# A change to a kernel

A Trainium2 kernel in Tile for eight cores. Each change is traced through the code before it is run; then its result is given, and at the end why.

## The kernel

This version passes the check below. Parts that the changes do not touch are left out, as marked.

~~~python
import numpy as np
import ml_dtypes
from concourse import mybir
from concourse.replica_groups import get_dma_mask_from_physical, logical_to_physical_core_id, CoreAddress
BF = mybir.dt.bfloat16
F32 = mybir.dt.float32
I32 = mybir.dt.int32
ALU = mybir.AluOpType
ACT = mybir.ActivationFunctionType
AX = mybir.AxisListType
ET = mybir.EngineType
B, N, H, S, NH, HD, MLP = 4, 128, 128, 77, 16, 8, 512
G = J = 4
EPS = 1e-6
SCALE = HD ** -0.5
LIM = (80.0 / SCALE) ** 2
LIM_QK = LIM ** 0.5
LIM_QC, LIM_KC = 512.0, 100.0
assert LIM_QC * LIM_KC <= LIM * 1.0001
BETA2 = 16.0
def input_shard_spec():
    s = ("core_a", "core_b", "hbm")
    return {"x": (s, None, None), "cond_1024": (s, None), "ctx_1024": (s, None, None)}
LAT = {"pe": 200, "act": 200, "dve": 150, "pool": 90, "dma": 0}
UNITS = {"s": 2, "m": 4}
# ... lines 26 to 28 left out
    def __init__(self, kind):
        self.uses, self.phys, self.kind, self.first = 0, None, kind, None
class Plan:
    def __init__(self):
        self.ops, self.wr, self.rd, self.given = [], {}, {}, {}
    def bank(self, kind="m"):
        return Bank(kind)
    def input(self, key, t):
        self.given[key] = t
    def add(self, alts, fn, r=(), w=(), banks=(), tail=0, name=""):
        o = Op()
        o.alts, o.fn, o.banks, o.tail, o.name = alts, fn, list(banks), tail, name
        o.deps, o.succ, o.fresh, o.t0 = set(), [], [], 0
        for b in o.banks:
            if b.uses == 0:
                o.fresh.append(b)
                b.first = o
            else:
                o.deps.add(b.first)
            b.uses += 1
        for k in r:
            if k in self.wr:
                o.deps |= set(self.wr[k])
            else:
                o.t0 = max(o.t0, self.given[k])
            self.rd.setdefault(k, []).append(o)
        for k in w:
            o.deps |= set(self.rd.get(k, [])) | set(self.wr.get(k, []))
            self.wr[k], self.rd[k] = [o], []
        o.deps.discard(o)
        for d in o.deps:
            d.succ.append(o)
        self.ops.append(o)
        return o
    def solve(self, window, act_cost, spread):
        for o in reversed(self.ops):
            e, c = min(o.alts, key=lambda a: a[1])
            o.rank = c + max([s.rank + LAT[e] for s in o.succ] + [o.tail * spread])
        free = {"pe": 0.0, "act": 0.0, "dve": 0.0, "pool": 0.0}
        unit_free = {k: [0.0] * n for k, n in UNITS.items()}
        in_use = {k: [False] * n for k, n in UNITS.items()}
        uses, left, order = {}, {o: len(o.deps) for o in self.ops}, []
        ready = [o for o in self.ops if not o.deps]
        while ready:
# ... lines 73 to 110 left out
            for n in o.succ:
                left[n] -= 1
                if left[n] == 0:
                    ready.append(n)
        assert len(order) == len(self.ops)
        order.sort(key=lambda o: o.start)
        return max(o.end for o in order), order
    def best(self):
        tries = [(w, a, s) for w in (0, 40, 100, 200) for a in (-100, 0, 100, 200) for s in (0, 500, 1000, 1500, 2000, 3000)]
        t = min(tries, key=lambda t: self.solve(*t)[0])
        return self.solve(*t)[1]
class Direct:
    def __init__(self, run, units):
        self.run, self.units, self.n = run, units, {k: 0 for k in units}
    def bank(self, kind="m"):
        b = Bank(kind)
        b.phys = self.units[kind][self.n[kind] % len(self.units[kind])]
        self.n[kind] += 1
        return b
    def add(self, alts, fn, r=(), w=(), banks=(), tail=0, name=""):
        self.run(alts[0][0], fn, banks)
def kernel(tc, ins, outs):
    nc = tc.nc
    W = {k[len("L0_xcond_"):]: v for k, v in ins.items() if k.startswith("L0_xcond_")}
    cst_dram = nc.inline_tensor(np.eye(128, dtype=np.float32).astype(ml_dtypes.bfloat16), name="cst_table")
    hb_dram = nc.inline_tensor(np.kron(np.eye(NH), np.ones((HD, HD))).astype(ml_dtypes.bfloat16), name="head_table")
    with (
        tc.sbuf_pool(name="w", bufs=1) as wp,
        tc.psum_pool(name="ps", bufs=1) as ps,
    ):
        gath = wp.tile([128, 8, 4 * H], BF, name="gath")
        with tc.collective(replica_groups=[list(range(8))], shared_outs=[gath[:]], sems=B) as cc:
            body(tc, nc, outs[0], ins, W, cst_dram, hb_dram, wp, ps, gath, cc)
def dve_c(n, k=65):
    return n / 0.96 + k
def act_c(n, k=51):
    return n / 1.2 + k
def body(tc, nc, out, ins, W, cst_dram, hb_dram, wp, ps, gath, cc):
    pe, dve, act, pool = nc.tensor, nc.vector, nc.scalar, nc.gpsimd
    act.preload_act_table_set("natural_log_exp_and_others")
    E = {"pe": pe, "dve": dve, "act": act, "pool": pool}
    unit_tiles = {"s": [ps.tile([128, 1024], F32, name=f"pair{i}") for i in range(UNITS["s"])],
                  "m": [ps.tile([128, 512], F32, name=f"bank{i}") for i in range(UNITS["m"])]}
    def tl(shape, dt, name):
        return wp.tile(shape, dt, name=name)
    def mm(o, l, r, start=True, stop=True):
        pe.matmul(o, lhsT=l, rhs=r, start=start, stop=stop, skip_group_check=True)
    x = tl([128, B, H], BF, "x")
    cnd = tl([B, H], BF, "cnd")
    ctx = tl([S, B, H], BF, "ctx")
    cst = tl([128, 128], BF, "cst")
    hb = tl([128, 128], BF, "hb")
    wmod = tl([128, 6 * H], BF, "wmod")
    wqkv = tl([128, 3 * H], BF, "wqkv")
    wkvc = tl([128, 2 * H], BF, "wkvc")
    wproj = tl([128, H], BF, "wproj")
    wqc = tl([128, H], BF, "wqc")
    wcp = tl([128, H], BF, "wcp")
    w1 = tl([128, MLP], BF, "w1")
    w2 = tl([128, 4, H], BF, "w2")
    brow = {}
    e0 = tl([128, 128], BF, "e0")
# ... lines 173 to 175 left out
        brow[k] = tl([128, n], BF, k)
# ... lines 177 to 184 left out
    okt = tl([128, B + 1], F32, "okt")
# ... lines 186 to 188 left out
    dve.memset(mhalf[:], -0.5)
    def bsl(k, a=0, n=128):
        return brow[k][:, a:a + n]
    def bias_load(eng, k):
        eng.dma_start(out=brow[k][0:1, :], in_=W[k][:].unsqueeze(0))
    xs = [ins["x"][b].rearrange("(p q) h -> q p h", q=4) for b in range(B)]
    nc.sync.dma_start(out=x[:, 0], in_=xs[0])
    act.dma_start(out=cnd[:], in_=ins["cond_1024"][:, :])
    nc.sync.dma_start(out=wmod[:], in_=W["W_mod"][:, :])
    act.dma_start(out=cst[:], in_=cst_dram[:, :])
    nc.sync.dma_start(out=x[:, 1], in_=xs[1])
    act.dma_start(out=wqkv[:], in_=W["W_qkv"][:, :])
    nc.sync.dma_start(out=x[:, 2], in_=xs[2])
    act.dma_start(out=x[:, 3], in_=xs[3])
    nc.sync.dma_start(out=hb[:], in_=hb_dram[:, :])
    nc.sync.dma_start(out=ctx[:], in_=ins["ctx_1024"].rearrange("b s h -> s b h"))
    nc.sync.dma_start(out=wkvc[:], in_=W["W_kvc"][:, :])
    nc.sync.dma_start(out=wproj[:], in_=W["W_proj"][:, :])
    bias_load(pool, "b_mod")
    bias_load(pool, "b_qkv")
    nc.sync.dma_start(out=wqc[:], in_=W["W_qc"][:, :])
# ... lines 210 to 215 left out
    bias_load(nc.sync, "b_mlp2")
    nc.sync.dma_start(out=w1[:], in_=W["W_mlp1"][:, :])
    bias_load(nc.sync, "b_mlp1")
    ident = cst[:, :]
    wkm_t = tl([128, J * 136], BF, "wkm")
    wkcm_t = tl([128, J * 136], BF, "wkcm")
    vp = tl([128, B, NH, HD + 1], BF, "vp")
    vcp = tl([S, B, NH, HD + 1], BF, "vcp")
    rows = tl([128, 2 * B + 1, H], BF, "rows")
    pool.memset(wkm_t[:], 0.0)
    pool.memset(wkcm_t[:], 0.0)
    pool.memset(vp[:], 1.0)
    pool.memset(vcp[:], 1.0)
    pool.memset(rows[:], 0.0)
    wkm = wkm_t[:, 0:512].rearrange("p (j c) -> p j c", j=J)
    wkcm = wkcm_t[:, 0:512].rearrange("p (j c) -> p j c", j=J)
    def masked_fill(t, src):
        dst = t[:].rearrange("p (j r) -> p j r", j=J)[:, :, 0:128].rearrange("p j (g r) -> p j g r", g=G)[:, :, :, 0:HD]
        return lambda e, _: E[e].tensor_copy(dst, src.rearrange("p (g j d) -> p j g d", g=G, j=J))
    ex = tl([128, B], F32, "ex")
    cT = tl([128, B], BF, "cT")
    cTr = tl([128, B, 128], BF, "cTr")
    mod = tl([128, 4, B], F32, "mod")
    xh = tl([128, B, H], BF, "xh")
    xnT = tl([128, B, N], BF, "xnT")
    qT = tl([128, B, N], BF, "qT")
    km = tl([128, B, J, N], BF, "km")
    ch = tl([S, B, H], BF, "ch")
    ctxT = tl([128, B, S], BF, "ctxT")
    kcm = tl([128, J, B, S], BF, "kcm")
    gates = tl([128, 2, B, H], BF, "gates")
    wpg = tl([128, B, H], BF, "wpg")
    w2g = tl([128, B, 4, H], BF, "w2g")
    vbs = tl([128, 2], BF, "vbs")
    pt = tl([128, 2, B, G, J * 128], BF, "pt")
    rec = tl([128, 2, B, NH], F32, "rec")
    on = tl([128, 2, B, NH, HD], BF, "on")
    oT = tl([128, 2, B, N], BF, "oT")
    x1 = tl([128, B, H], F32, "x1")
    x2 = tl([128, B, H], F32, "x2")
    xh2 = tl([128, 2, B, H], BF, "xh2")
    xt2 = tl([128, B, N], BF, "xt2")
    qc = tl([128, B, N], BF, "qc")
# ... lines 259 to 261 left out
    mv = tl([128, 4, B, 2], F32, "mv")
    rs = tl([128, 4, B], F32, "rs")
    ve = tl([128, 4, B], F32, "ve")
    nm = tl([128, 4, B], F32, "nm")
    sq = tl([128, B, 2, N], BF, "sq")
    skc = tl([128, B, S], BF, "skc")
    gm = tl([128, 128], F32, "gm")
    lam = tl([128, 1], F32, "lam")
    bq = tl([128, 128], BF, "bq")
    junk = tl([128, 64], BF, "junk")
# ... lines 272 to 276 left out
    def f32(bk, *shape):
        n = int(np.prod(shape))
        v = unit_tiles[bk.kind][bk.phys][:, 0:n]
        if len(shape) == 2:
            v = v.rearrange("p (a b) -> p a b", a=shape[0])
        return v
    def bf(bk, *shape):
        n = int(np.prod(shape))
        v = unit_tiles[bk.kind][bk.phys][:].bitcast(BF)[:, 0:n]
        if len(shape) == 2:
            v = v.rearrange("p (a b) -> p a b", a=shape[0])
        return v
    def copy(e, o, i):
        (act.copy if e == "act" else E[e].tensor_copy)(o, i)
    def flexc(n):
        return [("dve", dve_c(n)), ("act", act_c(n))]
    P128 = 75
    def lnorm_stats(p, i, b, src, key, P=128):
        p.add([("dve", 202)], lambda e, _: dve.bn_stats(out=st[0:P, i, b, 0:6], in_=src), r=[key], w=[("st", i, b)], name=f"st{i}{b}")
        p.add([("dve", 78)], lambda e, _: dve.bn_aggr(out=mv[0:P, i, b], in_=st[0:P, i, b]), r=[("st", i, b)], w=[("mv", i, b)])
    def rstd_act(p, i, bs, P=128):
        a, b = bs[0], bs[-1] + 1
# ... lines 299 to 302 left out
    def rstd_pool(p, i, b):
        p.add([("pool", 505)], lambda e, _: pool.tensor_tensor(out=rs[:, i, b:b + 1], in0=mv[:, i, b, 1:2], in1=mhalf[:], op=ALU.pow),
              r=[("mv", i, b)], w=[("rs", i, b)], name=f"pow{i}{b}")
    def normalize(p, alts, i, b, o, src, skey, okey, P=128):
        if any(e == "pool" for e, _ in alts):
            p.add([("pool", 100)], lambda e, _: pool.tensor_scalar(out=nm[0:P, i, b:b + 1], in0=mv[0:P, i, b, 0:1], scalar1=-1.0, scalar2=1.0,
                                                                   op0=ALU.mult, op1=ALU.mult), r=[("mv", i, b)], w=[("nm", i, b)])
        def f(e, _):
            if e == "pool":
                pool.tensor_scalar(out=o, in0=src, scalar1=nm[0:P, i, b:b + 1], scalar2=rs[0:P, i, b:b + 1], op0=ALU.add, op1=ALU.mult)
            else:
                dve.tensor_scalar(out=o, in0=src, scalar1=mv[0:P, i, b, 0:1], scalar2=rs[0:P, i, b:b + 1], op0=ALU.subtract, op1=ALU.mult)
        p.add(alts, f, r=[skey, ("mv", i, b), ("rs", i, b)] + ([("nm", i, b)] if len(alts) > 1 else []), w=[okey], name=f"norm{i}{b}")
    def modulation(p):
# ... lines 317 to 324 left out
        def f(e, bk):
            mps = f32(bk[0], 4, B)
            for i, ch_ in enumerate((0, 1, 3, 4)):
                mm(mps[:, i], wmod[:, ch_ * H:(ch_ + 1) * H], cT[:], stop=False)
                if ch_ in (1, 4):
                    mm(mps[:, i], e0[:], ones[:, 0:B], start=False, stop=False)
                mm(mps[:, i], bsl("b_mod", ch_ * H), e0[:, 0:1].to_broadcast([128, B]), start=False)
        p.add([("pe", 300)], f, r=["cT", "wmod", "b_mod"], w=["mps"], banks=[m])
        p.add([("dve", 85)], lambda e, bk: dve.tensor_copy(mod[:], f32(bk[0], 4, B)), r=["mps"], w=["mod"], banks=[m], name="mod")
    def transpose_to(p, src, skey, okey, evac, alts, r=(), name=""):
        k = p.bank()
        p.add([("pe", P128)], lambda e, bk: pe.transpose(bf(bk[0], 128), src, ident), r=[skey, "cst"], w=[okey + ("ps",)], banks=[k],
              name="T" + name)
        p.add(alts, lambda e, bk: evac(e, bf(bk[0], 128)), r=[okey + ("ps",)] + list(r), w=[okey], banks=[k], name="tev" + name)
    def affine(e, o, i, s, t):
        if e == "act":
            act.activation(o, i, ACT.Identity, scale=s, bias=t)
        else:
            E[e].tensor_scalar(out=o, in0=i, scalar1=s, scalar2=t, op0=ALU.mult, op1=ALU.add)
    def keep(e, o, i, ok):
        if e == "act":
            act.activation(o, i, ACT.Copy, scale=ok)
        else:
            dve.tensor_scalar(out=o, in0=i, scalar1=ok, scalar2=None, op0=ALU.mult)
    def queries(p, b):
        k = p.bank()
        def fq(e, bk):
            mm(f32(bk[0], 256)[:, 0:128], wqkv[:, 0:H], xnT[:, b], stop=False)
            mm(f32(bk[0], 256)[:, 0:128], bsl("b_qkv"), e0[:], start=False)
            mm(f32(bk[0], 256)[:, 128:256], wqkv[:, H:2 * H], xnT[:, b])
        p.add([("pe", 3 * P128)], fq, r=[("xnT", b), "wqkv", "b_qkv"], w=[("qps", b)], banks=[k])
        return k
    def front(p, b):
        normalize(p, [("dve", 223)], 0, b, xh[:, b], x[:, b], ("x", 0, b), ("xh", b))
        transpose_to(p, xh[:, b], ("xh", b), ("xnT", b), lambda e, i: affine(e, xnT[:, b], i, mod[:, 1, b:b + 1], mod[:, 0, b:b + 1]),
                     [("dve", 252), ("act", 343)], r=["mod"], name=f"x{b}")
        k = p.bank()
        def fk(e, bk):
            for j in range(J):
                mm(f32(bk[0], J, 128)[:, j], wkm[:, j], xnT[:, b])
        p.add([("pe", 4 * P128)], fk, r=[("xnT", b), "wkm"], w=[("kps", b)], banks=[k])
        p.add(flexc(512), lambda e, bk: copy(e, km[:, b], f32(bk[0], J, 128)), r=[("kps", b)], w=[("km", b)], banks=[k], name=f"km{b}")
        q = queries(p, b)
        p.add([("act", act_c(256))], lambda e, bk: act.activation(sq[:, b].rearrange("p a n -> p (a n)"), f32(bk[0], 256), ACT.Square),
              r=[("qps", b)], w=[("sq", b)], banks=[q], name=f"sq{b}")
        n = p.bank()
        def fn(e, bk):
            for a in range(2):
                mm(f32(bk[0], 512)[:, 16 * a:16 * a + 16], sq[:, b, a], hb[:, 0:128:HD])
        p.add([("pe", 60)], fn, r=[("sq", b), "hb"], w=[("nps", b)], banks=[n])
        p.add([("dve", 165)], lambda e, bk: dve.tensor_scalar(out=junk[:, 0:32], in0=f32(bk[0], 512)[:, 0:32], scalar1=LIM_QK, scalar2=0.0,
                                                             op0=ALU.is_gt, op1=ALU.add, accum_out=viol[:, b:b + 1]),
              r=[("nps", b)], w=[("viol", b)], banks=[n])
        p.add([("pe", 30)], lambda e, bk: mm(f32(bk[0], 512)[:, 64:65], ones[:], viol[:, b:b + 1]), r=[("viol", b)], w=[("tot", b)], banks=[n])
# ... lines 379 to 386 left out
    def front_again(p, b):
        q = queries(p, b)
        p.add([("dve", 0)], lambda e, bk: copy(e, qT[:, b], f32(bk[0], 128)), banks=[q])
    def front_v(p, b):
        v = p.bank()
        p.add([("pe", P128)], lambda e, bk: mm(f32(bk[0], 128), xnT[:, b], wqkv[:, 2 * H:3 * H]), r=[("xnT", b), "wqkv"], w=[("vps", b)], banks=[v])
        p.add(flexc(128), lambda e, bk: copy(e, vp[:, b, :, 0:HD], f32(bk[0], NH, HD)), r=[("vps", b)], w=[("vp", b)], banks=[v], name=f"vp{b}")
    def scores(p, i, b, q, keys, nk, rk, safe, scale=SCALE):
        ss = [p.bank("s") for _ in range(2)]
        for half in range(2):
            gs = (2 * half, 2 * half + 1)
            def f(e, bk, gs=gs):
                for j in range(J):
                    for n, g in enumerate(gs):
                        r = slice(32 * g, 32 * g + 32)
                        mm(f32(bk[0], 1024)[0:nk, n * 512 + j * 128:n * 512 + (j + 1) * 128], keys(j)[r], q[r], start=j == 0, stop=j == J - 1)
            p.add([("pe", 4 * P128 + 160)], f, r=rk, w=[("S", i, b, half)], banks=[ss[half]], name=f"S{i}{b}{half}")
        if safe:
            for g in range(G):
                r = slice(32 * g, 32 * g + 32)
                k = p.bank()
                def f(e, bk, r=r, g=g):
                    fp = f32(bk[0], J, 128)
                    for j in range(J):
                        mm(fp[:, j, 0:nk], q[r], keys(j)[r])
                    dve.tensor_reduce(out=ngm[:, g], in_=fp[:, :, 0:nk], axis=AX.X, op=ALU.max, negate=True)
                p.add([("pe", 0)], f, banks=[k])
            def f(e, bk):
                dve.tensor_tensor(out=dg[:], in0=ident.unsqueeze(1).to_broadcast([128, NH, 128]),
                                  in1=ngm[:].rearrange("p g j -> p (g j)").unsqueeze(2).to_broadcast([128, NH, 128]), op=ALU.mult)
                for g in range(G):
                    mm(f32(bk[g // 2], 1024)[0:nk, (g % 2) * 512:(g % 2 + 1) * 512], ones[:, 0:nk],
                       dg[:, 4 * g:4 * g + 4].rearrange("p j n -> p (j n)"), start=False)
            p.add([("dve", 0)], f, banks=ss)
        for half in range(2):
            def f(e, bk, half=half):
                act.activation(pt[0:nk, i, b, 2 * half:2 * half + 2].rearrange("p g n -> p (g n)"), f32(bk[0], 1024)[0:nk, :], ACT.Exp,
                               scale=scale[0:nk, :] if not isinstance(scale, float) else scale)
            p.add([("act", act_c(1024) + (0 if isinstance(scale, float) else 93))], f, r=[("S", i, b, half)] + ([] if isinstance(scale, float) else [("ok", b)]),
                  w=[("pt", i, b, half)], banks=[ss[half]], name=f"exp{i}{b}{half}")
    def values(p, i, b, v, nk, vk):
        o = p.bank()
        for half in range(2):
            def f(e, bk, half=half):
                op = f32(bk[0], NH, HD + 1)
                for h in range(8 * half, 8 * half + 8):
                    mm(op[:, h], pt[0:nk, i, b, h // 4, (h % 4) * 128:(h % 4 + 1) * 128], v[:, h])
            p.add([("pe", 220)], f, r=[("pt", i, b, half), vk], w=[("O", i, b, half)], banks=[o], name=f"PV{i}{b}{half}")
        ok = [("O", i, b, half) for half in range(2)]
        p.add([("dve", 165)], lambda e, bk: dve.reciprocal(rec[:, i, b], f32(bk[0], NH, HD + 1)[:, :, HD]), r=ok, w=[("rec", i, b)], banks=[o],
              name=f"rec{i}{b}")
        p.add([("dve", 202)], lambda e, bk: dve.tensor_tensor(out=on[:, i, b], in0=f32(bk[0], NH, HD + 1)[:, :, 0:HD],
                                                              in1=rec[:, i, b].unsqueeze(2).to_broadcast([128, NH, HD]), op=ALU.mult),
              r=ok + [("rec", i, b)], w=[("on", i, b)], banks=[o], name=f"on{i}{b}")
        transpose_to(p, on[:, i, b].rearrange("p h d -> p (h d)"), ("on", i, b), ("oT", i, b), lambda e, t: copy(e, oT[:, i, b], t),
                     [("dve", 131), ("act", 158)], name=f"o{i}{b}")
    def residual(p, n, b, o, prev, pkey, pairs, bias, rk):
        k = p.bank()
        def f(e, bk):
            pp = f32(bk[0], 128)
            mm(pp, e0[:], bias, stop=False)
            for i, (l, w) in enumerate(pairs):
                mm(pp, l, w, start=False, stop=i == len(pairs) - 1)
        p.add([("pe", (len(pairs) + 1) * P128)], f, r=rk, w=[("rp", n, b)], banks=[k], name=f"proj{n}{b}")
        p.add([("dve", 202)], lambda e, bk: dve.tensor_tensor(out=o, in0=f32(bk[0], 128), in1=prev, op=ALU.add),
              r=[("rp", n, b), pkey], w=[("x", n, b)], banks=[k], name=f"add{n}{b}", tail=(B - 1 - b) if n == 3 else 0)
    def self_scores(p, b, safe=False):
        scores(p, 0, b, qT[:, b], lambda j: km[:, b, j], N, [("qT", b), ("km", b)], safe, SCALE if safe or b else okt[:, 0:1])
    def self_out(p, b):
        values(p, 0, b, vp[:, b], N, ("vp", b))
        residual(p, 1, b, x1[:, b], x[:, b], ("x", 0, b), [(oT[:, 0, b], wpg[:, b])], rows[:, b], [("oT", 0, b), "wpg", "rows_a"])
    def ln2(p, i, b, src, key):
        lnorm_stats(p, i, b, src, key)
        rstd_pool(p, i, b)
        normalize(p, [("dve", 256), ("pool", 425)], i, b, xh2[:, i - 2, b], src, key, ("xh2", i, b))
    def cross_scores(p, b, safe=False):
        ln2(p, 2, b, x1[:, b], ("x", 1, b))
        transpose_to(p, xh2[:, 0, b], ("xh2", 2, b), ("xt2", b), lambda e, t: copy(e, xt2[:, b], t), [("dve", 131), ("act", 158)], name=f"l2{b}")
        k = p.bank()
        def f(e, bk):
            mm(f32(bk[0], 128), bsl("b_qc"), e0[:], stop=False)
            mm(f32(bk[0], 128), wqc[:], xt2[:, b], start=False)
        p.add([("pe", 2 * P128)], f, r=[("xt2", b), "wqc", "b_qc"], w=[("qcp", b)], banks=[k])
        p.add(flexc(128), lambda e, bk: copy(e, qc[:, b], f32(bk[0], 128)), r=[("qcp", b)], w=[("qc", b)], banks=[k], name=f"qc{b}")
        scores(p, 1, b, qc[:, b], lambda j: kcm[:, j, b], S, [("qc", b), "kcm"], safe)
    def cross_out(p, b):
        values(p, 1, b, vcp[:, b], S, "vcp")
        residual(p, 2, b, x2[:, b], x1[:, b], ("x", 1, b), [(oT[:, 1, b], wcp[:])], rows[:, 2 * B], [("oT", 1, b), "wcp", "rows_c"])
    def mlp(p, b):
        ln2(p, 3, b, x2[:, b], ("x", 2, b))
        transpose_to(p, xh2[:, 1, b], ("xh2", 3, b), ("xt3", b), lambda e, t: affine(e, xt3[:, b], t, mod[:, 3, b:b + 1], mod[:, 2, b:b + 1]),
                     [("dve", 252), ("act", 343)], name=f"l3{b}")
        k = p.bank()
        def f(e, bk):
            for c in range(4):
                mm(f32(bk[0], 4, 128)[:, c], bsl("b_mlp1", c * 128), ones[:], stop=False)
                mm(f32(bk[0], 4, 128)[:, c], w1[:, c * 128:(c + 1) * 128], xt3[:, b], start=False)
# ... lines 484 to 490 left out
                 [("hs", b), ("w2g", b), "rows_m"])
    def context_keys(p, bs, ok):
        a, z = bs[0], bs[-1] + 1
        n = (z - a) * S
        for j in range(J):
            k = p.bank()
            p.add([("pe", 200)], lambda e, bk, j=j: mm(f32(bk[0], n), wkcm[:, j], ctxT[:, a:z].rearrange("p b s -> p (b s)")),
                  r=["ctxT", "wkcm"], w=[("kcp", j)], banks=[k])
            def f(e, bk, j=j):
                i, o = f32(bk[0], n), kcm[:, j, a:z].rearrange("p b s -> p (b s)")
                copy(e, o, i) if ok is None else keep(e, o, i, ok)
            p.add([("dve", dve_c(n, 119)), ("act", act_c(n, 144))], f, r=[("kcp", j), "okc"], w=[("kcm", j)], banks=[k], name=f"kcm{j}")
        if isinstance(p, Plan):
            p.wr["kcm"] = sum([p.wr[("kcm", j)] for j in range(J)], [])
    def context(p):
        for b in range(B):
# ... lines 507 to 511 left out
        def f(e, bk):
            for b in range(B):
                pe.transpose(bf(bk[0], B, 128)[:, b, 0:S], ch[:, b], cst[0:S, 0:S])
        p.add([("pe", 4 * P128)], f, r=[("ch", b) for b in range(B)] + ["cst"], w=["ctp"], banks=[k])
        p.add([("dve", 225), ("act", act_c(308))], lambda e, bk: copy(e, ctxT[:], bf(bk[0], B, 128)[:, :, 0:S]), r=["ctp"], w=["ctxT"], banks=[k])
        ctxTf = ctxT[:].rearrange("p b s -> p (b s)")
        k = p.bank()
        p.add([("pe", 200)], lambda e, bk: mm(f32(bk[0], B * S), wkvc[:, 0:H], ctxTf), r=["ctxT", "wkvc"], w=["kplain"], banks=[k])
        p.add([("act", act_c(308))], lambda e, bk: act.activation(skc[:].rearrange("p b s -> p (b s)"), f32(bk[0], B * S), ACT.Square),
              r=["kplain"], w=["skc"], banks=[k])
        n = p.bank()
        def f(e, bk):
            for b in range(B):
                mm(f32(bk[0], 512)[0:S, 16 * b:16 * b + 16], skc[:, b], hb[:, 0:128:HD])
        p.add([("pe", 120)], f, r=["skc", "hb"], w=["npc"], banks=[n])
        p.add([("dve", 200)], lambda e, bk: dve.tensor_scalar(out=junk[0:S, 0:64], in0=f32(bk[0], 512)[0:S, 0:64], scalar1=LIM_KC, scalar2=0.0,
                                                             op0=ALU.is_gt, op1=ALU.add, accum_out=violc[0:S, 0:1]), r=["npc"], w=["vc0"], banks=[n])
        p.add([("pool", 200)], lambda e, _: pool.tensor_scalar(out=bq[:], in0=bsl("b_qc"), scalar1=BETA2 ** -0.5, scalar2=1.0, op0=ALU.mult, op1=ALU.mult),
              r=["b_qc"], w=["bq"])
        g = p.bank()
        def f(e, bk):
            mm(f32(bk[0], 128), wqc[:], wqc[:], stop=False)
            mm(f32(bk[0], 128), bq[:], bq[:], start=False)
# ... lines 535 to 539 left out
        def f(e, bk):
            mm(f32(bk[0], 512)[:, 64:65], ones[:], violc[:, 0:1], stop=False)
            mm(f32(bk[0], 512)[:, 64:65], ones[:], violc[:, 1:2], start=False)
        p.add([("pe", 60)], f, r=["vc0", "vc1"], w=["totc"], banks=[n])
        p.add([("dve", 68)], lambda e, bk: dve.tensor_scalar(out=okt[:, B:B + 1], in0=f32(bk[0], 512)[:, 64:65], scalar1=0.5, scalar2=None, op0=ALU.is_le),
              r=["totc"], w=["okc"], banks=[n])
        context_keys(p, list(range(B)), okt[:, B:B + 1])
        k = p.bank()
        def f(e, bk):
            for b in range(B):
                mm(f32(bk[0], B, H)[0:S, b], ctxT[:, b], wkvc[:, H:2 * H])
        p.add([("pe", 4 * P128)], f, r=["ctxT", "wkvc"], w=["vcps"], banks=[k])
        p.add(flexc(512), lambda e, bk: copy(e, vcp[:, :, :, 0:HD], f32(bk[0], 512)[0:S].rearrange("p (b h d) -> p b h d", b=B, h=NH)),
              r=["vcps"], w=["vcp"], banks=[k])
    def gate(p, i, ch_):
        k = p.bank()
        def f(e, bk):
            gp = f32(bk[0], B, H)
            for b in range(B):
                mm(gp[:, b], cTr[:, b], wmod[:, ch_ * H:(ch_ + 1) * H], stop=False)
                mm(gp[:, b], e0[:], bsl("b_mod", ch_ * H), start=False)
        p.add([("pe", 8 * P128)], f, r=["cTr", "wmod", "b_mod"], w=[("gp", i)], banks=[k])
        p.add(flexc(512), lambda e, bk: copy(e, gates[:, i].rearrange("p b h -> p (b h)"), f32(bk[0], 512)), r=[("gp", i)], w=[("gate", i)],
              banks=[k], name=f"gate{i}")
    def gates_(p):
        p.add([("pool", 550), ("dve", 335)], lambda e, _: E[e].tensor_copy(cTr[:], cT[:].unsqueeze(2).to_broadcast([128, B, 128])), r=["cT"], w=["cTr"])
        gate(p, 0, 2)
        p.add([("pool", 1107), ("dve", 335)], lambda e, _: E[e].tensor_tensor(
            out=wpg[:], in0=gates[:, 0], in1=wproj[:].unsqueeze(1).to_broadcast([128, B, H]), op=ALU.mult), r=[("gate", 0), "wproj"], w=["wpg"])
        k = p.bank()
        def f(e, bk):
            mm(f32(bk[0], 2)[:, 0:1], bsl("b_qkv", 2 * H), e0[:, 0:1])
            mm(f32(bk[0], 2)[:, 1:2], bsl("b_kvc", H), e0[:, 0:1])
        p.add([("pe", 60)], f, r=["b_qkv", "b_kvc"], w=["vb"], banks=[k])
        p.add([("dve", 67)], lambda e, bk: dve.tensor_copy(vbs[:], f32(bk[0], 2)), r=["vb"], w=["vbs"], banks=[k])
        r = p.bank()
        def f(e, bk):
            rp = f32(bk[0], 2, H)
            mm(rp[0:1, 0], vbs[:, 0:1], wproj[:], stop=False)
            mm(rp[0:1, 0], e0[:, 0:1], bsl("b_proj"), start=False)
            mm(rp[0:1, 1], vbs[:, 1:2], wcp[:], stop=False)
            mm(rp[0:1, 1], e0[:, 0:1], bsl("b_cproj"), start=False)
        p.add([("pe", 4 * P128)], f, r=["vbs", "wproj", "wcp", "b_proj", "b_cproj"], w=["rp"], banks=[r])
        p.add([("dve", 600)], lambda e, bk: dve.tensor_tensor(
            out=rows[0:1, 0:B], in0=gates[0:1, 0], in1=f32(bk[0], 2, H)[0:1, 0:1].to_broadcast([1, B, H]), op=ALU.mult),
            r=["rp", ("gate", 0)], w=["rows_a"], banks=[r])
        p.add(flexc(128), lambda e, bk: copy(e, rows[0:1, 2 * B], f32(bk[0], 2, H)[0:1, 1]), r=["rp"], w=["rows_c"], banks=[r])
        gate(p, 1, 5)
        for b in range(B):
            p.add([("pool", 1107), ("dve", 335)], lambda e, _, b=b: E[e].tensor_tensor(
                out=w2g[:, b], in0=w2[:], in1=gates[:, 1, b].unsqueeze(1).to_broadcast([128, 4, H]), op=ALU.mult),
                r=[("gate", 1), "w2"], w=[("w2g", b)])
        p.add([("pool", 1107), ("dve", 335)], lambda e, _: E[e].tensor_tensor(
            out=rows[0:1, B:2 * B], in0=gates[0:1, 1], in1=brow["b_mlp2"][0:1, :].unsqueeze(1).to_broadcast([1, B, H]), op=ALU.mult),
            r=[("gate", 1), "b_mlp2"], w=["rows_m"])
    p = Plan()
    for key, t in ((("x", 0, 0), 2400), ("cnd", 2650), ("wmod", 3400), ("cst", 3700), (("x", 0, 1), 3950), ("wqkv", 4300), (("x", 0, 2), 4500),
                   (("x", 0, 3), 4800), ("b_mod", 4000), ("hb", 5000), ("b_qkv", 4900), ("ctx", 5500), ("wkvc", 5800), ("wproj", 6200), ("wqc", 6500),
                   ("b_qc", 6900), ("b_kvc", 7300), ("b_proj", 7700), ("wcp", 8100), ("b_cproj", 8500), ("w2", 9200), ("b_mlp2", 9500), ("w1", 10000), ("b_mlp1", 10400)):
        p.input(key, t)
    p.add([("act", 1500)], lambda e, _: None)
    p.add([("dve", 1800)], lambda e, _: None)
    p.add([("pool", 4500)], lambda e, _: None)
    p.add([("pool", 230), ("dve", 300)], masked_fill(wkm_t, wqkv[:, H:2 * H]), r=["wqkv"], w=["wkm"])
    p.add([("pool", 230), ("dve", 300)], masked_fill(wkcm_t, wkvc[:, 0:H]), r=["wkvc"], w=["wkcm"])
    modulation(p)
    for b in range(B):
        lnorm_stats(p, 0, b, x[:, b], ("x", 0, b))
# ... lines 608 to 624 left out
    order = p.best()
# ... lines 626 to 637 left out
    def ship(bs):
        with tc.manual_schedule(engines={ET.SP}):
            for b in bs:
                nc.sync.dma_start(out=out[b].rearrange("(p q) f -> q p f", q=4), in_=y[:, b])
            for arm in tc.SwitchCoreId([ET.Pool, ET.SP], n=128):
                rk = arm.logical % 8
                if rk == 0:
                    if bs[0] == 0:
                        cc.wait_entry_barrier(synchronizes=[])
                    for b in bs:
                        part = gath[32 * b:32 * b + 32]
                        cc.wait_inc(cc.sems[b], 4 * (3 * 16 + 4 * 8), acquire=[part])
                        nc.sync.dma_start(out=out.rearrange("(r b) n h -> b r (n h)", b=B)[b].rearrange("r (p m) -> p r m", p=32)[:, 1:8],
                                          in_=part[:, 1:8])
                else:
                    tgt = logical_to_physical_core_id(arm.logical - rk, arm.node_id_4)
                    for b in bs:
                        for q in range(4):
                            cc.remote_dma(gath[32 * b:32 * b + 32, rk, q * H:(q + 1) * H], y[32 * q:32 * q + 32, b],
                                          remote_sem=cc.sems[b], pid=CoreAddress.from_physical(tgt).pnc,
                                          routing_id=arm.pa.rid, dma_engine_mask=get_dma_mask_from_physical(arm.pa.phys, tgt))
    def trace(ops):
        with tc.manual_schedule():
            for o in ops:
                o.fn(o.eng, o.banks)
# ... lines 663 to 671 left out
~~~

## The check

Each version is built for the chip and then run in the instruction-level simulator with its race detector on. The run must end, and the outputs must be finite and agree with the reference within bounds. A version can fail by a data race, a semaphore race, a deadlock, NaN or inf, wrong values, a read of memory that it has not written, or a refusal by the build. The simulator fills memory that was never written with NaN and refuses most reads of bytes that still belong to an earlier tile. Tile gives a tile its slot at its first write; tiles of one tag take their slots in the order in which the code first writes them, while other ready work may be reordered; a deadlock over slots is found when the kernel is built.

## Change 1, to the kernel above

~~~diff
--- before.py
+++ after.py
@@ -1,3 +1,4 @@
+import random
 import numpy as np
 import ml_dtypes
 from concourse import mybir
@@ -10,6 +11,7 @@
 AX = mybir.AxisListType
 ET = mybir.EngineType
 B, N, H, S, NH, HD, MLP = 4, 128, 128, 77, 16, 8, 512
+SP = 80
 G = J = 4
 EPS = 1e-6
 SCALE = HD ** -0.5
@@ -60,10 +62,14 @@
             d.succ.append(o)
         self.ops.append(o)
         return o
-    def solve(self, window, act_cost, spread):
+    def solve(self, window, act_cost, spread, seed=None):
         for o in reversed(self.ops):
             e, c = min(o.alts, key=lambda a: a[1])
             o.rank = c + max([s.rank + LAT[e] for s in o.succ] + [o.tail * spread])
+        if seed is not None:
+            rnd = random.Random(seed)
+            for o in self.ops:
+                o.rank *= rnd.uniform(0.93, 1.07)
         free = {"pe": 0.0, "act": 0.0, "dve": 0.0, "pool": 0.0}
         unit_free = {k: [0.0] * n for k, n in UNITS.items()}
         in_use = {k: [False] * n for k, n in UNITS.items()}
@@ -114,11 +120,12 @@
                     ready.append(n)
         assert len(order) == len(self.ops)
         order.sort(key=lambda o: o.start)
-        return max(o.end for o in order), order
+        return max(o.end + (2100 if o.tail else 0) for o in order), order
     def best(self):
         tries = [(w, a, s) for w in (0, 40, 100, 200) for a in (-100, 0, 100, 200) for s in (0, 500, 1000, 1500, 2000, 3000)]
-        t = min(tries, key=lambda t: self.solve(*t)[0])
-        return self.solve(*t)[1]
+        tries = sorted((self.solve(*t)[0], t) for t in tries)[:8]
+        tries += [(self.solve(*t, i)[0], (*t, i)) for _, t in tries for i in range(40)]
+        return self.solve(*min(tries)[1])[1]
 class Direct:
     def __init__(self, run, units):
         self.run, self.units, self.n = run, units, {k: 0 for k in units}
@@ -133,6 +140,10 @@
     nc = tc.nc
     W = {k[len("L0_xcond_"):]: v for k, v in ins.items() if k.startswith("L0_xcond_")}
     cst_dram = nc.inline_tensor(np.eye(128, dtype=np.float32).astype(ml_dtypes.bfloat16), name="cst_table")
+    mask = np.zeros((128, J, 128), np.float32)
+    for h in range(NH):
+        mask[h * HD:(h + 1) * HD, h % J] = 1.0
+    mk_dram = nc.inline_tensor(mask.astype(ml_dtypes.bfloat16), name="slot_table")
     hb_dram = nc.inline_tensor(np.kron(np.eye(NH), np.ones((HD, HD))).astype(ml_dtypes.bfloat16), name="head_table")
     with (
         tc.sbuf_pool(name="w", bufs=1) as wp,
@@ -140,12 +151,12 @@
     ):
         gath = wp.tile([128, 8, 4 * H], BF, name="gath")
         with tc.collective(replica_groups=[list(range(8))], shared_outs=[gath[:]], sems=B) as cc:
-            body(tc, nc, outs[0], ins, W, cst_dram, hb_dram, wp, ps, gath, cc)
+            body(tc, nc, outs[0], ins, W, cst_dram, hb_dram, mk_dram, wp, ps, gath, cc)
 def dve_c(n, k=65):
     return n / 0.96 + k
 def act_c(n, k=51):
     return n / 1.2 + k
-def body(tc, nc, out, ins, W, cst_dram, hb_dram, wp, ps, gath, cc):
+def body(tc, nc, out, ins, W, cst_dram, hb_dram, mk_dram, wp, ps, gath, cc):
     pe, dve, act, pool = nc.tensor, nc.vector, nc.scalar, nc.gpsimd
     act.preload_act_table_set("natural_log_exp_and_others")
     E = {"pe": pe, "dve": dve, "act": act, "pool": pool}
@@ -160,6 +171,7 @@
     ctx = tl([S, B, H], BF, "ctx")
     cst = tl([128, 128], BF, "cst")
     hb = tl([128, 128], BF, "hb")
+    mk = tl([128, J, 128], BF, "mk")
     wmod = tl([128, 6 * H], BF, "wmod")
     wqkv = tl([128, 3 * H], BF, "wqkv")
     wkvc = tl([128, 2 * H], BF, "wkvc")
@@ -193,14 +205,15 @@
         eng.dma_start(out=brow[k][0:1, :], in_=W[k][:].unsqueeze(0))
     xs = [ins["x"][b].rearrange("(p q) h -> q p h", q=4) for b in range(B)]
     nc.sync.dma_start(out=x[:, 0], in_=xs[0])
-    act.dma_start(out=cnd[:], in_=ins["cond_1024"][:, :])
+    nc.sync.dma_start(out=cnd[:], in_=ins["cond_1024"][:, :])
+    nc.sync.dma_start(out=cst[:], in_=cst_dram[:, :])
     nc.sync.dma_start(out=wmod[:], in_=W["W_mod"][:, :])
-    act.dma_start(out=cst[:], in_=cst_dram[:, :])
     nc.sync.dma_start(out=x[:, 1], in_=xs[1])
-    act.dma_start(out=wqkv[:], in_=W["W_qkv"][:, :])
+    nc.sync.dma_start(out=wqkv[:], in_=W["W_qkv"][:, :])
     nc.sync.dma_start(out=x[:, 2], in_=xs[2])
-    act.dma_start(out=x[:, 3], in_=xs[3])
+    nc.sync.dma_start(out=mk[:], in_=mk_dram[:, :, :])
     nc.sync.dma_start(out=hb[:], in_=hb_dram[:, :])
+    nc.sync.dma_start(out=x[:, 3], in_=xs[3])
     nc.sync.dma_start(out=ctx[:], in_=ins["ctx_1024"].rearrange("b s h -> s b h"))
     nc.sync.dma_start(out=wkvc[:], in_=W["W_kvc"][:, :])
     nc.sync.dma_start(out=wproj[:], in_=W["W_proj"][:, :])
@@ -217,21 +230,14 @@
     nc.sync.dma_start(out=w1[:], in_=W["W_mlp1"][:, :])
     bias_load(nc.sync, "b_mlp1")
     ident = cst[:, :]
-    wkm_t = tl([128, J * 136], BF, "wkm")
-    wkcm_t = tl([128, J * 136], BF, "wkcm")
     vp = tl([128, B, NH, HD + 1], BF, "vp")
     vcp = tl([S, B, NH, HD + 1], BF, "vcp")
-    rows = tl([128, 2 * B + 1, H], BF, "rows")
-    pool.memset(wkm_t[:], 0.0)
-    pool.memset(wkcm_t[:], 0.0)
+    rows = tl([128, 2 * B, H], BF, "rows")
+    ctxT = tl([128, B, SP], BF, "ctxT")
     pool.memset(vp[:], 1.0)
+    pool.memset(ctxT[:], 0.0)
     pool.memset(vcp[:], 1.0)
     pool.memset(rows[:], 0.0)
-    wkm = wkm_t[:, 0:512].rearrange("p (j c) -> p j c", j=J)
-    wkcm = wkcm_t[:, 0:512].rearrange("p (j c) -> p j c", j=J)
-    def masked_fill(t, src):
-        dst = t[:].rearrange("p (j r) -> p j r", j=J)[:, :, 0:128].rearrange("p j (g r) -> p j g r", g=G)[:, :, :, 0:HD]
-        return lambda e, _: E[e].tensor_copy(dst, src.rearrange("p (g j d) -> p j g d", g=G, j=J))
     ex = tl([128, B], F32, "ex")
     cT = tl([128, B], BF, "cT")
     cTr = tl([128, B, 128], BF, "cTr")
@@ -241,12 +247,12 @@
     qT = tl([128, B, N], BF, "qT")
     km = tl([128, B, J, N], BF, "km")
     ch = tl([S, B, H], BF, "ch")
-    ctxT = tl([128, B, S], BF, "ctxT")
-    kcm = tl([128, J, B, S], BF, "kcm")
+    kT = tl([128, B, N], BF, "kT")
+    kcT = tl([128, B, SP], BF, "kcT")
+    kcm = tl([128, J, B, SP], BF, "kcm")
     gates = tl([128, 2, B, H], BF, "gates")
     wpg = tl([128, B, H], BF, "wpg")
     w2g = tl([128, B, 4, H], BF, "w2g")
-    vbs = tl([128, 2], BF, "vbs")
     pt = tl([128, 2, B, G, J * 128], BF, "pt")
     rec = tl([128, 2, B, NH], F32, "rec")
     on = tl([128, 2, B, NH, HD], BF, "on")
@@ -264,7 +270,7 @@
     ve = tl([128, 4, B], F32, "ve")
     nm = tl([128, 4, B], F32, "nm")
     sq = tl([128, B, 2, N], BF, "sq")
-    skc = tl([128, B, S], BF, "skc")
+    skc = tl([128, B, SP], BF, "skc")
     gm = tl([128, 128], F32, "gm")
     lam = tl([128, 1], F32, "lam")
     bq = tl([128, 128], BF, "bq")
@@ -290,7 +296,7 @@
         (act.copy if e == "act" else E[e].tensor_copy)(o, i)
     def flexc(n):
         return [("dve", dve_c(n)), ("act", act_c(n))]
-    P128 = 75
+    P128 = 107
     def lnorm_stats(p, i, b, src, key, P=128):
         p.add([("dve", 202)], lambda e, _: dve.bn_stats(out=st[0:P, i, b, 0:6], in_=src), r=[key], w=[("st", i, b)], name=f"st{i}{b}")
         p.add([("dve", 78)], lambda e, _: dve.bn_aggr(out=mv[0:P, i, b], in_=st[0:P, i, b]), r=[("st", i, b)], w=[("mv", i, b)])
@@ -305,7 +311,7 @@
               r=[("mv", i, b)], w=[("rs", i, b)], name=f"pow{i}{b}")
     def normalize(p, alts, i, b, o, src, skey, okey, P=128):
         if any(e == "pool" for e, _ in alts):
-            p.add([("pool", 100)], lambda e, _: pool.tensor_scalar(out=nm[0:P, i, b:b + 1], in0=mv[0:P, i, b, 0:1], scalar1=-1.0, scalar2=1.0,
+            p.add([("pool", 151)], lambda e, _: pool.tensor_scalar(out=nm[0:P, i, b:b + 1], in0=mv[0:P, i, b, 0:1], scalar1=-1.0, scalar2=1.0,
                                                                    op0=ALU.mult, op1=ALU.mult), r=[("mv", i, b)], w=[("nm", i, b)])
         def f(e, _):
             if e == "pool":
@@ -358,13 +364,10 @@
         normalize(p, [("dve", 223)], 0, b, xh[:, b], x[:, b], ("x", 0, b), ("xh", b))
         transpose_to(p, xh[:, b], ("xh", b), ("xnT", b), lambda e, i: affine(e, xnT[:, b], i, mod[:, 1, b:b + 1], mod[:, 0, b:b + 1]),
                      [("dve", 252), ("act", 343)], r=["mod"], name=f"x{b}")
-        k = p.bank()
-        def fk(e, bk):
-            for j in range(J):
-                mm(f32(bk[0], J, 128)[:, j], wkm[:, j], xnT[:, b])
-        p.add([("pe", 4 * P128)], fk, r=[("xnT", b), "wkm"], w=[("kps", b)], banks=[k])
-        p.add(flexc(512), lambda e, bk: copy(e, km[:, b], f32(bk[0], J, 128)), r=[("kps", b)], w=[("km", b)], banks=[k], name=f"km{b}")
         q = queries(p, b)
+        p.add(flexc(128), lambda e, bk: copy(e, kT[:, b], f32(bk[0], 256)[:, 128:256]), r=[("qps", b)], w=[("kT", b)], banks=[q], name=f"kT{b}")
+        p.add([("dve", 335), ("pool", 1107)], lambda e, _: E[e].tensor_tensor(
+            out=km[:, b], in0=kT[:, b].unsqueeze(1).to_broadcast([128, J, N]), in1=mk[:], op=ALU.mult), r=[("kT", b), "mk"], w=[("km", b)], name=f"km{b}")
         p.add([("act", act_c(256))], lambda e, bk: act.activation(sq[:, b].rearrange("p a n -> p (a n)"), f32(bk[0], 256), ACT.Square),
               r=[("qps", b)], w=[("sq", b)], banks=[q], name=f"sq{b}")
         n = p.bank()
@@ -372,7 +375,7 @@
             for a in range(2):
                 mm(f32(bk[0], 512)[:, 16 * a:16 * a + 16], sq[:, b, a], hb[:, 0:128:HD])
         p.add([("pe", 60)], fn, r=[("sq", b), "hb"], w=[("nps", b)], banks=[n])
-        p.add([("dve", 165)], lambda e, bk: dve.tensor_scalar(out=junk[:, 0:32], in0=f32(bk[0], 512)[:, 0:32], scalar1=LIM_QK, scalar2=0.0,
+        p.add([("dve", 98)], lambda e, bk: dve.tensor_scalar(out=junk[:, 0:32], in0=f32(bk[0], 512)[:, 0:32], scalar1=LIM_QK, scalar2=0.0,
                                                              op0=ALU.is_gt, op1=ALU.add, accum_out=viol[:, b:b + 1]),
               r=[("nps", b)], w=[("viol", b)], banks=[n])
         p.add([("pe", 30)], lambda e, bk: mm(f32(bk[0], 512)[:, 64:65], ones[:], viol[:, b:b + 1]), r=[("viol", b)], w=[("tot", b)], banks=[n])
@@ -389,7 +392,10 @@
         p.add([("dve", 0)], lambda e, bk: copy(e, qT[:, b], f32(bk[0], 128)), banks=[q])
     def front_v(p, b):
         v = p.bank()
-        p.add([("pe", P128)], lambda e, bk: mm(f32(bk[0], 128), xnT[:, b], wqkv[:, 2 * H:3 * H]), r=[("xnT", b), "wqkv"], w=[("vps", b)], banks=[v])
+        def f(e, bk):
+            mm(f32(bk[0], 128), xnT[:, b], wqkv[:, 2 * H:3 * H], stop=False)
+            mm(f32(bk[0], 128), e0[:], bsl("b_qkv", 2 * H), start=False)
+        p.add([("pe", 2 * P128)], f, r=[("xnT", b), "wqkv", "b_qkv"], w=[("vps", b)], banks=[v])
         p.add(flexc(128), lambda e, bk: copy(e, vp[:, b, :, 0:HD], f32(bk[0], NH, HD)), r=[("vps", b)], w=[("vp", b)], banks=[v], name=f"vp{b}")
     def scores(p, i, b, q, keys, nk, rk, safe, scale=SCALE):
         ss = [p.bank("s") for _ in range(2)]
@@ -400,7 +406,7 @@
                     for n, g in enumerate(gs):
                         r = slice(32 * g, 32 * g + 32)
                         mm(f32(bk[0], 1024)[0:nk, n * 512 + j * 128:n * 512 + (j + 1) * 128], keys(j)[r], q[r], start=j == 0, stop=j == J - 1)
-            p.add([("pe", 4 * P128 + 160)], f, r=rk, w=[("S", i, b, half)], banks=[ss[half]], name=f"S{i}{b}{half}")
+            p.add([("pe", 330)], f, r=rk, w=[("S", i, b, half)], banks=[ss[half]], name=f"S{i}{b}{half}")
         if safe:
             for g in range(G):
                 r = slice(32 * g, 32 * g + 32)
@@ -468,10 +474,10 @@
             mm(f32(bk[0], 128), wqc[:], xt2[:, b], start=False)
         p.add([("pe", 2 * P128)], f, r=[("xt2", b), "wqc", "b_qc"], w=[("qcp", b)], banks=[k])
         p.add(flexc(128), lambda e, bk: copy(e, qc[:, b], f32(bk[0], 128)), r=[("qcp", b)], w=[("qc", b)], banks=[k], name=f"qc{b}")
-        scores(p, 1, b, qc[:, b], lambda j: kcm[:, j, b], S, [("qc", b), "kcm"], safe)
+        scores(p, 1, b, qc[:, b], lambda j: kcm[:, j, b, 0:S], S, [("qc", b), "kcm"], safe)
     def cross_out(p, b):
         values(p, 1, b, vcp[:, b], S, "vcp")
-        residual(p, 2, b, x2[:, b], x1[:, b], ("x", 1, b), [(oT[:, 1, b], wcp[:])], rows[:, 2 * B], [("oT", 1, b), "wcp", "rows_c"])
+        residual(p, 2, b, x2[:, b], x1[:, b], ("x", 1, b), [(oT[:, 1, b], wcp[:])], bsl("b_cproj"), [("oT", 1, b), "wcp", "b_cproj"])
     def mlp(p, b):
         ln2(p, 3, b, x2[:, b], ("x", 2, b))
         transpose_to(p, xh2[:, 1, b], ("xh2", 3, b), ("xt3", b), lambda e, t: affine(e, xt3[:, b], t, mod[:, 3, b:b + 1], mod[:, 2, b:b + 1]),
@@ -491,15 +497,15 @@
                  [("hs", b), ("w2g", b), "rows_m"])
     def context_keys(p, bs, ok):
         a, z = bs[0], bs[-1] + 1
-        n = (z - a) * S
+        n = (z - a) * SP
+        if ok is None:
+            k = p.bank()
+            p.add([("pe", 0)], lambda e, bk: mm(f32(bk[0], n), wkvc[:, 0:H], ctxT[:, a:z].rearrange("p b s -> p (b s)")), banks=[k])
+            p.add([("dve", 0)], lambda e, bk: copy(e, kcT[:, a:z].rearrange("p b s -> p (b s)"), f32(bk[0], n)), banks=[k])
         for j in range(J):
-            k = p.bank()
-            p.add([("pe", 200)], lambda e, bk, j=j: mm(f32(bk[0], n), wkcm[:, j], ctxT[:, a:z].rearrange("p b s -> p (b s)")),
-                  r=["ctxT", "wkcm"], w=[("kcp", j)], banks=[k])
-            def f(e, bk, j=j):
-                i, o = f32(bk[0], n), kcm[:, j, a:z].rearrange("p b s -> p (b s)")
-                copy(e, o, i) if ok is None else keep(e, o, i, ok)
-            p.add([("dve", dve_c(n, 119)), ("act", act_c(n, 144))], f, r=[("kcp", j), "okc"], w=[("kcm", j)], banks=[k], name=f"kcm{j}")
+            p.add([("dve", 230), ("pool", 750)], lambda e, _, j=j: E[e].tensor_tensor(
+                out=kcm[:, j, a:z], in0=kcT[:, a:z], in1=mk[:, j, 0:SP].unsqueeze(1).to_broadcast([128, z - a, SP]), op=ALU.mult),
+                r=["kcT", "mk"], w=[("kcm", j)], name=f"kcm{j}")
         if isinstance(p, Plan):
             p.wr["kcm"] = sum([p.wr[("kcm", j)] for j in range(J)], [])
     def context(p):
@@ -513,18 +519,18 @@
             for b in range(B):
                 pe.transpose(bf(bk[0], B, 128)[:, b, 0:S], ch[:, b], cst[0:S, 0:S])
         p.add([("pe", 4 * P128)], f, r=[("ch", b) for b in range(B)] + ["cst"], w=["ctp"], banks=[k])
-        p.add([("dve", 225), ("act", act_c(308))], lambda e, bk: copy(e, ctxT[:], bf(bk[0], B, 128)[:, :, 0:S]), r=["ctp"], w=["ctxT"], banks=[k])
+        p.add([("dve", 225), ("act", act_c(308))], lambda e, bk: copy(e, ctxT[:, :, 0:S], bf(bk[0], B, 128)[:, :, 0:S]), r=["ctp"], w=["ctxT"], banks=[k])
         ctxTf = ctxT[:].rearrange("p b s -> p (b s)")
-        k = p.bank()
-        p.add([("pe", 200)], lambda e, bk: mm(f32(bk[0], B * S), wkvc[:, 0:H], ctxTf), r=["ctxT", "wkvc"], w=["kplain"], banks=[k])
-        p.add([("act", act_c(308))], lambda e, bk: act.activation(skc[:].rearrange("p b s -> p (b s)"), f32(bk[0], B * S), ACT.Square),
-              r=["kplain"], w=["skc"], banks=[k])
+        kc = p.bank()
+        p.add([("pe", 270)], lambda e, bk: mm(f32(bk[0], B * SP), wkvc[:, 0:H], ctxTf), r=["ctxT", "wkvc"], w=["kplain"], banks=[kc])
+        p.add([("act", act_c(320))], lambda e, bk: act.activation(skc[:].rearrange("p b s -> p (b s)"), f32(bk[0], B * SP), ACT.Square),
+              r=["kplain"], w=["skc"], banks=[kc])
         n = p.bank()
         def f(e, bk):
             for b in range(B):
-                mm(f32(bk[0], 512)[0:S, 16 * b:16 * b + 16], skc[:, b], hb[:, 0:128:HD])
+                mm(f32(bk[0], 512)[0:S, 16 * b:16 * b + 16], skc[:, b, 0:S], hb[:, 0:128:HD])
         p.add([("pe", 120)], f, r=["skc", "hb"], w=["npc"], banks=[n])
-        p.add([("dve", 200)], lambda e, bk: dve.tensor_scalar(out=junk[0:S, 0:64], in0=f32(bk[0], 512)[0:S, 0:64], scalar1=LIM_KC, scalar2=0.0,
+        p.add([("dve", 131)], lambda e, bk: dve.tensor_scalar(out=junk[0:S, 0:64], in0=f32(bk[0], 512)[0:S, 0:64], scalar1=LIM_KC, scalar2=0.0,
                                                              op0=ALU.is_gt, op1=ALU.add, accum_out=violc[0:S, 0:1]), r=["npc"], w=["vc0"], banks=[n])
         p.add([("pool", 200)], lambda e, _: pool.tensor_scalar(out=bq[:], in0=bsl("b_qc"), scalar1=BETA2 ** -0.5, scalar2=1.0, op0=ALU.mult, op1=ALU.mult),
               r=["b_qc"], w=["bq"])
@@ -543,12 +549,15 @@
         p.add([("pe", 60)], f, r=["vc0", "vc1"], w=["totc"], banks=[n])
         p.add([("dve", 68)], lambda e, bk: dve.tensor_scalar(out=okt[:, B:B + 1], in0=f32(bk[0], 512)[:, 64:65], scalar1=0.5, scalar2=None, op0=ALU.is_le),
               r=["totc"], w=["okc"], banks=[n])
-        context_keys(p, list(range(B)), okt[:, B:B + 1])
-        k = p.bank()
-        def f(e, bk):
+        p.add([("dve", dve_c(320, 119)), ("act", act_c(320, 144))], lambda e, bk: keep(e, kcT[:].rearrange("p b s -> p (b s)"), f32(bk[0], B * SP), okt[:, B:B + 1]),
+              r=["kplain", "okc"], w=["kcT"], banks=[kc], name="kcT")
+        context_keys(p, list(range(B)), okt)
+        k = p.bank()
+        def f(e, bk):
+            mm(f32(bk[0], B, H)[0:S], e0[:, 0:S], bsl("b_kvc", H).unsqueeze(1).to_broadcast([128, B, H]), stop=False)
             for b in range(B):
-                mm(f32(bk[0], B, H)[0:S, b], ctxT[:, b], wkvc[:, H:2 * H])
-        p.add([("pe", 4 * P128)], f, r=["ctxT", "wkvc"], w=["vcps"], banks=[k])
+                mm(f32(bk[0], B, H)[0:S, b], ctxT[:, b, 0:S], wkvc[:, H:2 * H], start=False)
+        p.add([("pe", 8 * P128)], f, r=["ctxT", "wkvc", "b_kvc"], w=["vcps"], banks=[k])
         p.add(flexc(512), lambda e, bk: copy(e, vcp[:, :, :, 0:HD], f32(bk[0], 512)[0:S].rearrange("p (b h d) -> p b h d", b=B, h=NH)),
               r=["vcps"], w=["vcp"], banks=[k])
     def gate(p, i, ch_):
@@ -566,24 +575,9 @@
         gate(p, 0, 2)
         p.add([("pool", 1107), ("dve", 335)], lambda e, _: E[e].tensor_tensor(
             out=wpg[:], in0=gates[:, 0], in1=wproj[:].unsqueeze(1).to_broadcast([128, B, H]), op=ALU.mult), r=[("gate", 0), "wproj"], w=["wpg"])
-        k = p.bank()
-        def f(e, bk):
-            mm(f32(bk[0], 2)[:, 0:1], bsl("b_qkv", 2 * H), e0[:, 0:1])
-            mm(f32(bk[0], 2)[:, 1:2], bsl("b_kvc", H), e0[:, 0:1])
-        p.add([("pe", 60)], f, r=["b_qkv", "b_kvc"], w=["vb"], banks=[k])
-        p.add([("dve", 67)], lambda e, bk: dve.tensor_copy(vbs[:], f32(bk[0], 2)), r=["vb"], w=["vbs"], banks=[k])
-        r = p.bank()
-        def f(e, bk):
-            rp = f32(bk[0], 2, H)
-            mm(rp[0:1, 0], vbs[:, 0:1], wproj[:], stop=False)
-            mm(rp[0:1, 0], e0[:, 0:1], bsl("b_proj"), start=False)
-            mm(rp[0:1, 1], vbs[:, 1:2], wcp[:], stop=False)
-            mm(rp[0:1, 1], e0[:, 0:1], bsl("b_cproj"), start=False)
-        p.add([("pe", 4 * P128)], f, r=["vbs", "wproj", "wcp", "b_proj", "b_cproj"], w=["rp"], banks=[r])
-        p.add([("dve", 600)], lambda e, bk: dve.tensor_tensor(
-            out=rows[0:1, 0:B], in0=gates[0:1, 0], in1=f32(bk[0], 2, H)[0:1, 0:1].to_broadcast([1, B, H]), op=ALU.mult),
-            r=["rp", ("gate", 0)], w=["rows_a"], banks=[r])
-        p.add(flexc(128), lambda e, bk: copy(e, rows[0:1, 2 * B], f32(bk[0], 2, H)[0:1, 1]), r=["rp"], w=["rows_c"], banks=[r])
+        p.add([("pool", 1107), ("dve", 335)], lambda e, _: E[e].tensor_tensor(
+            out=rows[0:1, 0:B], in0=gates[0:1, 0], in1=brow["b_proj"][0:1, :].unsqueeze(1).to_broadcast([1, B, H]), op=ALU.mult),
+            r=[("gate", 0), "b_proj"], w=["rows_a"])
         gate(p, 1, 5)
         for b in range(B):
             p.add([("pool", 1107), ("dve", 335)], lambda e, _, b=b: E[e].tensor_tensor(
@@ -593,15 +587,14 @@
             out=rows[0:1, B:2 * B], in0=gates[0:1, 1], in1=brow["b_mlp2"][0:1, :].unsqueeze(1).to_broadcast([1, B, H]), op=ALU.mult),
             r=[("gate", 1), "b_mlp2"], w=["rows_m"])
     p = Plan()
-    for key, t in ((("x", 0, 0), 2400), ("cnd", 2650), ("wmod", 3400), ("cst", 3700), (("x", 0, 1), 3950), ("wqkv", 4300), (("x", 0, 2), 4500),
-                   (("x", 0, 3), 4800), ("b_mod", 4000), ("hb", 5000), ("b_qkv", 4900), ("ctx", 5500), ("wkvc", 5800), ("wproj", 6200), ("wqc", 6500),
-                   ("b_qc", 6900), ("b_kvc", 7300), ("b_proj", 7700), ("wcp", 8100), ("b_cproj", 8500), ("w2", 9200), ("b_mlp2", 9500), ("w1", 10000), ("b_mlp1", 10400)):
+    for key, t in ((("x", 0, 0), 2460), ("cnd", 2760), ("cst", 3100), ("wmod", 3750), (("x", 0, 1), 3950), ("wqkv", 4350), (("x", 0, 2), 4650),
+                   ("mk", 5050), ("hb", 5350), (("x", 0, 3), 5650), ("b_mod", 4700), ("b_qkv", 5200), ("ctx", 6200), ("wkvc", 6500), ("wproj", 6900),
+                   ("wqc", 7200), ("b_qc", 7600), ("b_kvc", 7900), ("b_proj", 8300), ("wcp", 8700), ("b_cproj", 9000), ("w2", 9700),
+                   ("b_mlp2", 10000), ("w1", 10500), ("b_mlp1", 10800)):
         p.input(key, t)
     p.add([("act", 1500)], lambda e, _: None)
     p.add([("dve", 1800)], lambda e, _: None)
-    p.add([("pool", 4500)], lambda e, _: None)
-    p.add([("pool", 230), ("dve", 300)], masked_fill(wkm_t, wqkv[:, H:2 * H]), r=["wqkv"], w=["wkm"])
-    p.add([("pool", 230), ("dve", 300)], masked_fill(wkcm_t, wkvc[:, 0:H]), r=["wkvc"], w=["wkcm"])
+    p.add([("pool", 4000)], lambda e, _: None)
     modulation(p)
     for b in range(B):
         lnorm_stats(p, 0, b, x[:, b], ("x", 0, b))
~~~

### Trace

1. Hunks in diff order.
- `import random`, `SP = 80`: names only.
- `solve(..., seed=None)`: ranks scaled by 0.93 to 1.07; returned length gets 2100 for ops with a tail; `best` tries more tuples.
- `mk_dram`/`mk`: new table [128, 4, 128], SBUF tile of 1024 bytes per partition.
- Loads: `cnd`, `cst`, `wqkv` and `x[:, 3]` move from the ACT queue to SP; `mk` is added there.
- `wkm_t`, `wkcm_t` and `masked_fill` go; `ctxT` becomes [128, 4, 80] with a Pool memset; `rows` shrinks to 8 slots; `vbs` goes.
- New `kT`, `kcT`; `kcm` and `skc` padded to 80.
- `front`: bank `k` with `kps` goes; `kT` is copied from bank `q`, and `km` is a product with `mk`.
- `front_v`: v bias through the PE.
- Cross residual uses `bsl("b_cproj")`.
- `context_keys`: one product per j; the safe path refills `kcT`.
- `context`: bank `kc` lives until `kcT`; the `vcps` group gains a bias matmul.
- `gates_`: `rows_a` is gate times `b_proj`; `vb`, `rp` and `rows_c` go.
- Cost numbers and input times change.

2. `best`. `tries = sorted((self.solve(*t)[0], t) for t in tries)[:8]` gives pairs. The next comprehension is evaluated before `+=` extends the list, so it walks 8 pairs and adds 320 entries whose tuples have four items. `min(tries)` compares a float, then tuples of numbers; a three-item and a four-item tuple compare without error. `self.solve(*min(tries)[1])[1]` solves again, so `phys` comes from the chosen plan. `o.rank` is reset at the top of each solve, so seeds do not compound. Can a scaled rank break a dependency? Ops enter `ready` only when `left[n] == 0`, so rank only chooses among ready ops.

3. Mask against the old weights. Old: destination offset j*136 + g*32 + d, viewed with rows of 128, is slot j, column g*32 + j*8 + d. That is head h = 4g + j. New: `mask[h * HD:(h + 1) * HD, h % J] = 1.0`. For h = 0: rows 0–7, slot 0. For h = 6: rows 48–55, slot 2; the old form with g=1, j=2 gives 32+16 = 48. For h = 15: rows 120–127, slot 3. The output channels kept in each slot are the same, now on the partitions of `kT`.

4. `km`. `kT[:, b].unsqueeze(1).to_broadcast([128, J, N])` times `mk[:]` [128, 4, 128] into `km[:, b]` [128, 4, 128]. All three are in SBUF at partition 0, so Pool may run it and VectorE has both inputs in one quadrant. `kT` comes from columns 128:256 of the q bank, which `mm(f32(bk[0], 256)[:, 128:256], wqkv[:, H:2 * H], xnT[:, b])` writes without bias, as the old `kps` did. The fourth argument chain `qps` -> `kT` -> `km` is declared, and `mk` is in the inputs and is loaded by SP.

5. Do the `kT` copy and the Square collide? Both read bank q after `qps`, and the copy may be on VectorE while Square is on ScalarE. The Trainium skill's PSUM page makes two engines reading one bank and quadrant at once a collision. The bank is one tile, `unit_tiles["m"][phys]`, and Tile serializes same-bank pairs of two engines within a tensor; `o.fn` is traced under Tile, so that tracking adds the wait. The plan may underestimate the time, nothing more.

6. Start flags in bank q: columns 0:128 get start then accumulation, then columns 128:256 get a second start. The first group has finished, and the later `start` clears bits, not data. No later matmul accumulates there. Closed.

7. Context padding. `pool.memset(ctxT[:], 0.0)` writes all 320 columns; the copy then overwrites 0:77 of each 80. `ctxTf` has 320 columns, so `kplain` is 320 fp32, 1280 bytes in a 2048-byte bank. `skc` is written over all 320; `nps`-style reads take `skc[:, b, 0:S]`, M = 77, matching the `[0:S]` output. Columns 77–79 are zero in `kcT` and `kcm` and are excluded by `kcm[:, j, b, 0:S]`. No unwritten byte is read.

8. `kc` lifetime: matmul, Square, then `keep` with `r=["kplain", "okc"]`, all with `banks=[kc]`, so `uses` is 3. `okc` follows `totc`, `vc0`, `npc`, `skc`, so `keep` is after Square. The `okt` scaling moves from `kcm` to `kcT`; the mask product after it carries the scale through. `kcm` uses `mk[:, j, 0:SP]` [128, 80] broadcast to [128, 4, 80]; the mask is constant along that axis.

9. Could holding `kc` leave the planner without a bank? The `m` kind has 4. `kc` needs `n`, and for a time `g`; each front needs q and its own `n`. The removed `kps`, `kcp`, `vb` and `rp` banks relieve pressure. How `solve` grants fresh banks is in left-out lines, so this stays a residual risk, not a finding.

10. `vcps`. First matmul: stationary `e0[:, 0:S]`, moving b_kvc broadcast to [128, 4, 128], 512 columns, output partitions 0:77, start. It sets the bits of all 512 columns; the four matmuls with `start=False` write the same 77 partitions, 128 columns each (0:128, 128:256, 256:384, 384:512), and add. That fits the accumulation rule of the PSUM page and the 512-column limit. A zero-step moving operand was already in `modulation`.

11. Bias algebra. Old: `rows_a` = gate·(bv·Wproj + b_proj). New: v carries bv, and since `on` divides by the sum of the same weights (the ones column of `vp`, untouched by the 0:HD copy), the bias passes through as bv, then through `wpg` = gate·Wproj. `rows_a` keeps gate·b_proj. Cross: `vcp` carries its bias and `bsl("b_cproj")` replaces the row. `mm(pp, e0[:], bias, stop=False)` contracts all 128 partitions; the removed `mm(rp[0:1, 1], e0[:, 0:1], bsl("b_cproj"), start=False)` read the same 128 rows under the same name, and the passing result needs them finite and weighted to row 0. The fill itself is left out.

12. `rows` has slots 0..7: 0:B and B:2B are written, and the printed slot-8 reader is gone. The `mlp` residual is partly left out, but it depends on `rows_m`, which writes B:2B. `rows_a` reads `brow["b_proj"][0:1, :]`, broadcast like b_mlp2; its write of partition 0 follows the Pool memset through the tile.

13. Safe path. With `ok is None`, `kcT[:, a:z]` is refilled from `wkvc` and `ctxT`, then the four products run, `alts[0]` being VectorE. `f32(bk[0], n)` has n at most 320. `km` is unscaled, so it needs no redo. The redo body is partly left out; the signature of `context_keys` is unchanged.

14. Loads. All moved loads have one writer each, and Tile places the waits on their readers; queue order is not relied on. The input times feed only the planner. `mk_dram[:, :, :]` matches `mk`. SBUF: `mk`, `kT`, `kcT` and padding add about 2.8 KiB; `wkm_t`, `wkcm_t` and the slot removed give back about 2.4 KiB.

15. Weighing. No fault follows from a printed line. The riskiest new access is the `kT` read of bank q beside the Square, closed by Tile's same-bank serialization of one tile. What remains is the planner's bank granting with `kc` held, and how left-out lines use the new order. The forecast is a pass.

Verdict before the run: it passes the check (chance of passing: 83 in 100).

### Result

The version passed the check.

## Why change 1 passed

A near version was refused by the build:

~~~text
AssertionError: matmul output partition dimension mismatch: expected 80 (lhsT free dimension), but got 77
~~~

From that version to this one:

~~~diff
--- before.py
+++ after.py
@@ -475,5 +475,5 @@
         p.add([("pe", 2 * P128)], f, r=[("xt2", b), "wqc", "b_qc"], w=[("qcp", b)], banks=[k])
         p.add(flexc(128), lambda e, bk: copy(e, qc[:, b], f32(bk[0], 128)), r=[("qcp", b)], w=[("qc", b)], banks=[k], name=f"qc{b}")
-        scores(p, 1, b, qc[:, b], lambda j: kcm[:, j, b], S, [("qc", b), "kcm"], safe)
+        scores(p, 1, b, qc[:, b], lambda j: kcm[:, j, b, 0:S], S, [("qc", b), "kcm"], safe)
     def cross_out(p, b):
         values(p, 1, b, vcp[:, b], S, "vcp")
~~~

The context is padded from `S` = 77 to `SP` = 80 columns in `ctxT`, `kcT`, `kcm` and `skc`, while the cross-attention scores still have 77 keys. The easiest break is a reader that takes all 80. In `scores` the keys are the stationary operand, `keys(j)[r]`, and the output is `f32(bk[0], 1024)[0:nk, ...]` with `nk` = `S`, so 77 partitions. `lambda j: kcm[:, j, b, 0:S]` makes the stationary free size 77 too.

The near version passed `kcm[:, j, b]`, 80 columns, and the build refused it: "expected 80 (lhsT free dimension), but got 77". The rule, output partitions equal to the `lhsT` free size, comes from that message. The differing line is the only one between the versions, so the pair is certain. Before the change `kcm` was `[128, J, B, S]` and the bare index gave 77.

The other padded readers are cut likewise: `skc[:, b, 0:S]` and `ctxT[:, b, 0:S]` feed outputs of `[0:S]`. Whole 320-column uses are safe because `pool.memset(ctxT[:], 0.0)` writes the pad and `B * SP` fp32 is 1280 bytes of a 2048-byte bank.

The mask keeps the same channels per slot as the removed fill, and the v bias survives because `on` divides by the sum of its own weights.

The trace in hindsight. The forecast was right. Step 7 decided it: it quoted `kcm[:, j, b, 0:S]`, though as the line that keeps zero padding out; it checked 77 against `[0:S]` only for `skc`, and never matched the `kcm` slice to the `[0:nk]` output, which is what the near version broke. Step 9 rested on left-out lines of `solve`; the pass settles that the planner found banks with `kc` held. Step 11 leaned on the unseen fill of the bias rows, and the pass answers that for `b_cproj` in the simulator. Step 5's two reads of bank q, the `kT` copy and the Square, drew no error there; nothing was run on a chip. Step 13's safe path has part of its driver left out.

To carry over. When a buffer that serves as a matmul's stationary operand is padded, check at each reader that takes it as `lhsT` that its sliced free size equals the output's partition count, including readers reached through a lambda.
